# A change to a kernel

A Trainium2 kernel in Tile. Each change is traced through the code before it is run; then its result is given, and at the end why.

## The reference

~~~python
import numpy as np
import jax
import jax.numpy as jnp
def _softmax(x, axis=-1):
    return jax.nn.softmax(x, axis=axis)
def _gelu(x):
    return jax.nn.gelu(x, approximate=True)
def _silu(x):
    return jax.nn.silu(x)
def _sigmoid(x):
    return jax.nn.sigmoid(x)
def _layernorm(x, axis=-1, eps=1e-05):
    m = jnp.mean(x, axis=axis, keepdims=True)
    v = jnp.var(x, axis=axis, keepdims=True)
    return (x - m) / jnp.sqrt(v + eps)
def _scatter_add(tgt, idx, src, axis=0):
    return tgt.at[idx].add(src)
def _segment_sum(src, seg, n):
    return jax.ops.segment_sum(src, seg, n)
kernel_name = 'mk_cond_seq_d1_seqx_r2_a43de0'
def setup_inputs(seed: int=0):
    np.random.seed(seed)
    _w = jnp.asarray
    def _rec_inputs():
        import jax
        import jax.numpy as jnp
        _rk = jax.random.key(seed)
        x = 1.648e-05 + 1 * jax.random.normal(jax.random.fold_in(_rk, 1), (16, 512, 512), jnp.float32)
        _lenS = 512 - jax.random.randint(jax.random.fold_in(_rk, 7), (16,), 0, max(1, 512 // 4) + 1, jnp.int32)
        _lenS2 = 512 - jax.random.randint(jax.random.fold_in(_rk, 8), (16,), 0, max(1, 512 // 4) + 1, jnp.int32)
        cond_1024 = 0.00191187 + 0.999416 * jax.random.normal(jax.random.fold_in(_rk, 11), (16, 512), jnp.float32)
        _validS = jnp.arange(512)[None, :] < _lenS[:, None]
        _validS2 = jnp.arange(512)[None, :] < _lenS2[:, None]
        _causal = jnp.tril(jnp.ones((512, 512), dtype=bool))
        mask_BxSxSx11_ik0 = jnp.where(jnp.ones((16, 512, 512, 11), dtype=bool), 0, 1).astype(jnp.int32)
        return (x, cond_1024, mask_BxSxSx11_ik0)
    x, cond_1024, mask_BxSxSx11_ik0 = _rec_inputs()
    def _L0_cond_setup():
        import jax, jax.numpy as jnp
        import numpy as np
        NONGT = 20
        H = 16
        NEG = -9000000000000000.0
        def _gat_attention(self_feat, cond_adj, label_bias, Wq, bq, Wk, bk, Wout, bout):
            B, N, F = self_feat.shape
            ng = min(NONGT, N)
            dh = F // H
            kv = self_feat[:, :ng]
            qh = (self_feat @ Wq.T + bq).reshape(B, N, H, dh)
            kh = (kv @ Wk.T + bk).reshape(B, ng, H, dh)
            aff = jnp.einsum('bnhd,bmhd->bnhm', qh, kh) * (1.0 / np.sqrt(dh))
            mask = cond_adj[:, :, None, :] > 0
            aff = jnp.where(mask, aff, NEG) + label_bias[:, :, None, :]
            w = jax.nn.softmax(aff, axis=-1)
            out_t = jnp.einsum('bnhm,bmf->bnhf', w, kv)
            out = jnp.einsum('bnhf,hgf->bnhg', out_t, Wout) + bout.reshape(H, F // H)
            return out.reshape(B, N, F)
        def _forward(v, q, adj, W_self, b_self, w_bias, b_bias, Wq, bq, Wk, bk, Wout, bout):
            adj_f = adj.astype(jnp.float32)
            exp_v = v
            row_zero = exp_v.sum(-1) == 0
            q_exp = jnp.where(row_zero[..., None], 0.0, q[:, None, :])
            vcq = jnp.concatenate([exp_v, q_exp], axis=-1)
            self_feat = vcq @ W_self.T + b_self
            output = self_feat
            for d in range(2):
                A = adj_f if d == 0 else jnp.swapaxes(adj_f, 1, 2)
                A = A[:, :, :NONGT, :]
                cond = A.sum(-1)
                vb = A @ w_bias + b_bias
                output = output + _gat_attention(self_feat, cond, vb, Wq[d], bq[d], Wk[d], bk[d], Wout[d], bout[d])
            rel = jax.nn.relu(output)
            return exp_v + rel
        key = jax.random.key(seed)
        ks = jax.random.split(key, 8)
        B, N, L, F, Q = (128, 36, 11, 512, 512)
        IN = F + Q
        s = 0.02
        return {'v': jax.random.normal(ks[0], (B, N, F), jnp.float32), 'q': jax.random.normal(ks[1], (B, Q), jnp.float32), 'adj': jax.random.randint(ks[2], (B, N, N, L), 0, 2, jnp.int32), 'W_self': jax.random.normal(ks[3], (F, IN), jnp.float32) * s, 'b_self': jnp.zeros((F,), jnp.float32), 'w_bias': jax.random.normal(ks[4], (L,), jnp.float32) * s, 'b_bias': jnp.zeros((), jnp.float32), 'Wq': jax.random.normal(ks[5], (2, F, F), jnp.float32) * s, 'bq': jnp.zeros((2, F), jnp.float32), 'Wk': jax.random.normal(ks[6], (2, F, F), jnp.float32) * s, 'bk': jnp.zeros((2, F), jnp.float32), 'Wout': jax.random.normal(ks[7], (2, H, F // H, F), jnp.float32) * s, 'bout': jnp.zeros((2, F), jnp.float32)}
    _L0_cond_all = _L0_cond_setup()
    _L0_cond_in = {k: v for k, v in _L0_cond_all.items() if k in ('W_self', 'b_self', 'w_bias', 'b_bias', 'Wq', 'bq', 'Wk', 'bk', 'Wout', 'bout')}
    del _L0_cond_all
    return {'x': x, 'cond_1024': cond_1024, 'mask_BxSxSx11_ik0': mask_BxSxSx11_ik0, 'L0_cond_W_self': _L0_cond_in['W_self'], 'L0_cond_b_self': _L0_cond_in['b_self'], 'L0_cond_w_bias': _L0_cond_in['w_bias'], 'L0_cond_b_bias': _L0_cond_in['b_bias'], 'L0_cond_Wq': _L0_cond_in['Wq'], 'L0_cond_bq': _L0_cond_in['bq'], 'L0_cond_Wk': _L0_cond_in['Wk'], 'L0_cond_bk': _L0_cond_in['bk'], 'L0_cond_Wout': _L0_cond_in['Wout'], 'L0_cond_bout': _L0_cond_in['bout']}
def reference(x, cond_1024, mask_BxSxSx11_ik0, L0_cond_W_self, L0_cond_b_self, L0_cond_w_bias, L0_cond_b_bias, L0_cond_Wq, L0_cond_bq, L0_cond_Wk, L0_cond_bk, L0_cond_Wout, L0_cond_bout):
    import jax
    import jax.numpy as jnp
    def _L0_cond_ref(v, q, adj, W_self, b_self, w_bias, b_bias, Wq, bq, Wk, bk, Wout, bout):
        import jax, jax.numpy as jnp
        import numpy as np
        NONGT = 20
        H = 16
        NEG = -9000000000000000.0
        def _gat_attention(self_feat, cond_adj, label_bias, Wq, bq, Wk, bk, Wout, bout):
            B, N, F = self_feat.shape
            ng = min(NONGT, N)
            dh = F // H
            kv = self_feat[:, :ng]
            qh = (self_feat @ Wq.T + bq).reshape(B, N, H, dh)
            kh = (kv @ Wk.T + bk).reshape(B, ng, H, dh)
            aff = jnp.einsum('bnhd,bmhd->bnhm', qh, kh) * (1.0 / np.sqrt(dh))
            mask = cond_adj[:, :, None, :] > 0
            aff = jnp.where(mask, aff, NEG) + label_bias[:, :, None, :]
            w = jax.nn.softmax(aff, axis=-1)
            out_t = jnp.einsum('bnhm,bmf->bnhf', w, kv)
            out = jnp.einsum('bnhf,hgf->bnhg', out_t, Wout) + bout.reshape(H, F // H)
            return out.reshape(B, N, F)
        def _forward(v, q, adj, W_self, b_self, w_bias, b_bias, Wq, bq, Wk, bk, Wout, bout):
            adj_f = adj.astype(jnp.float32)
            exp_v = v
            row_zero = exp_v.sum(-1) == 0
            q_exp = jnp.where(row_zero[..., None], 0.0, q[:, None, :])
            vcq = jnp.concatenate([exp_v, q_exp], axis=-1)
            self_feat = vcq @ W_self.T + b_self
            output = self_feat
            for d in range(2):
                A = adj_f if d == 0 else jnp.swapaxes(adj_f, 1, 2)
                A = A[:, :, :NONGT, :]
                cond = A.sum(-1)
                vb = A @ w_bias + b_bias
                output = output + _gat_attention(self_feat, cond, vb, Wq[d], bq[d], Wk[d], bk[d], Wout[d], bout[d])
            rel = jax.nn.relu(output)
            return exp_v + rel
        return _forward(v, q, adj, W_self, b_self, w_bias, b_bias, Wq, bq, Wk, bk, Wout, bout)
    x = _L0_cond_ref(x, cond_1024, mask_BxSxSx11_ik0, L0_cond_W_self, L0_cond_b_self, L0_cond_w_bias, L0_cond_b_bias, L0_cond_Wq, L0_cond_bq, L0_cond_Wk, L0_cond_bk, L0_cond_Wout, L0_cond_bout)
    return x
_drawn_inputs = setup_inputs
def setup_inputs(seed=0):
    import zlib
    import numpy as np
    out = dict(_drawn_inputs(seed))
    spreads = {'L0_cond_b_self': (0.0, 0.1),
     'L0_cond_bq': (0.0, 0.1),
     'L0_cond_bk': (0.0, 0.1),
     'L0_cond_bout': (0.0, 0.1)}
    factors = {}
    for name, (base, spread) in spreads.items():
        noise = np.random.default_rng([zlib.crc32(name.encode()), seed]).standard_normal(out[name].shape)
        drawn = base * np.exp(spread * noise) if base else spread * noise
        out[name] = jnp.asarray(drawn.astype(out[name].dtype))
    for name, factor in factors.items():
        out[name] = (out[name] * factor).astype(out[name].dtype)
    return out
~~~

## The kernel

This version passes the check below. Parts that the changes do not touch are left out, as marked.

~~~python
from contextlib import ExitStack
import concourse.bass as bass
import concourse.tile as tile
from concourse import mybir
from concourse._compat import with_exitstack
F32 = mybir.dt.float32
I32 = mybir.dt.int32
AF = mybir.ActivationFunctionType
ALU = mybir.AluOpType
AX = mybir.AxisListType
P = 128
NEG = -9000000000000000.0
# ... lines 13 to 33 left out
):
    nc = tc.nc
    B, F, N = xT.shape
    NG, L = adj.shape[3], adj.shape[4]
    H, DH = 16, 32
    C = F // P
    HL = P // DH
    NT = N // P
    BM = B * NG
    S = 2 * NG
    W = H * S
    ND = NG - 1
    WD = H * 2 * ND
    R = P // HL
    HN = (N - NG) // 2
    SCALE = float(1.0 / DH**0.5)
    PSUM = bass.MemoryType.PSUM
    DRAM = bass.MemoryType.DRAM
    const = ctx.enter_context(tc.tile_pool(name="const", bufs=1))
    dram = ctx.enter_context(tc.tile_pool(name="dram", bufs=1, space=DRAM))
    late = ctx.enter_context(tc.tile_pool(name="late", bufs=1))
    load = ctx.enter_context(tc.tile_pool(name="load", bufs=2))
    sfp = ctx.enter_context(tc.tile_pool(name="sfp", bufs=3))
    msk = ctx.enter_context(tc.tile_pool(name="msk", bufs=2))
    ps_s = ctx.enter_context(tc.tile_pool(name="ps_s", bufs=2, space=PSUM))
    acc = {}
    def bank(name, at=None):
# ... lines 61 to 64 left out
    ws_s = const.tile([P, 4, 2, F // 2], F32, name="ws_s")
    qw = const.tile([P, C, B], F32, name="qw")
    qwD = const.tile([P, 2, B], F32, name="qwD")
    bo = const.tile([P, C], F32, name="bo")
    wb_sb = const.tile([P, L], F32, name="wb_sb")
    bb_sb = const.tile([P, 1], F32, name="bb_sb")
    kvn = const.tile([P, C, BM], F32, name="kvn")
    g0 = const.tile([P, C, WD], F32, tag="g", name="g0")
    zero = const.tile([P, HL * 2 * DH], F32, name="zero")
    cq_d = dram.tile([B, H, 2, NG], F32, name="cq_d")
    EARLY = 5
    parts_of = ((0, EARLY), (EARLY, B))
    vw_d = [dram.tile([2, C, (hi - lo) * NG, P], F32, name=f"vw_d{lo}") for lo, hi in parts_of]
    bd_d = [dram.tile([C, hi - lo, 32, HL, 2, DH], F32, name=f"bd_d{lo}") for lo, hi in parts_of]
    g_d = dram.tile([C * C, P, B - 2, WD // C], F32, name="g_d")
    g1_d = dram.tile([C * C, P, WD // C], F32, name="g1_d")
    nz_d = dram.tile([B, N], F32, name="nz_d")
# ... lines 82 to 88 stand in the diff
            tc.add_manual_dep(one.ins, other.ins.name, info, reason="loads in turn")
    def load_x(b, ks=range(C), ins=None):
        if ks[0] == 0:
            if b % 4 == 3:
                t = late.tile([P, B, HL, 2, ND], F32, tag="st", name=f"x{b}").rearrange("p b h d m -> p (b h d m)")
                xs[b] = t[:, : C * N].rearrange("p (c n) -> p c n", c=C)
            else:
                xs[b] = load.tile([P, C, N], F32, tag=f"x{b % 4}", name=f"x{b}", bufs=1)
        at = slice(ks[0], ks[-1] + 1)
        behind(nc.sync.dma_start(xs[b][:, at], xT[b].rearrange("(c p) n -> p c n", p=P)[:, at]), ins)
    def load_xn(b, h, ins=None, js=slice(0, 2)):
        if js.start == 0:
            xns[b, h] = load.tile([P, 2, F], F32, tag="xn", name=f"xn{b}_{h}")
        rows = xn[b].rearrange("(p h j) f -> p h j f", h=2, j=2)[:, h]
        behind(nc.sync.dma_start(xns[b, h][:, js], rows[:, js]), ins)
    def load_adj(b, h, ins=None, ts=slice(0, 2)):
# ... lines 105 to 108 left out
    def load_cq(b, ins=None):
        cqs[b] = load.tile([P, 2, HL, S], F32, tag="cq", name=f"cq{b}")
# ... lines 111 to 115 left out
    def load_keys(b, ks=range(C), ins=None):
        if ks[0] == 0:
            gs[b] = (gp if b % 2 else const).tile([P, C, WD], F32, tag="g", name=f"g{b}", bufs=1)
        src = g1_d if b == 1 else g_d[:, :, b - 2]
        at = slice(C * ks[0], C * (ks[-1] + 1))
        to = gs[b].rearrange("p c (a w) -> p (c a) w", a=C)[:, at]
        behind(nc.sync.dma_start(to, src.rearrange("x p w -> p x w")[:, at]), ins)
    def load_values(b, ins=None):
        vds[b] = gp.tile([P, 2, HL, 2, DH], F32, tag="vd", name=f"vd{b}", bufs=1)
        for a in range(HL):
            of = bd_d[b >= EARLY][a // 2 * 2 : a // 2 * 2 + 2, b if b < EARLY else b - EARLY]
            behind(nc.sync.dma_start(
                vds[b][bass.ts(a, R)].rearrange("p c e i g -> p c (e i g)"), of.rearrange("c r e i g -> r c (e i g)")
            ), ins if a == 0 else None)
# ... lines 130 to 135 left out
    def clear_rest(n, ins):
        rows = (B - EARLY) * 8
        to = bd_d[1][n // 2].rearrange("b r e i g -> (b r) (e i g)").rearrange("(n p) w -> p n w", p=rows)
# ... lines 139 to 141 left out
    def blocks(n):
        found = []
        bb = bd_d[n].rearrange("c b r e i g -> (c b) r e i g")
        vv = vw_d[n].rearrange("d c (b m) (e g) -> d (c b) m e g", m=NG, e=HL)
        for e in range(HL):
            for i in range(2):
                j = (e * S) // 32 + i
                for d in range(2):
                    lo = max(e * S + d * NG, 32 * j)
                    hi = min(e * S + (d + 1) * NG, 32 * j + 32)
                    if lo < hi:
                        m, r = lo - e * S - d * NG, lo - 32 * j
                        found.append((bb[:, r : r + hi - lo, e, i], vv[d, :, m : m + hi - lo, e]))
        return found
    def clears(b):
        at = cleared.count(b)
# ... lines 158 to 160 left out
    def spill(n, queue=nc.sync):
        for _ in range(n):
            queue.dma_start(*copies.pop(0))
    def row_sum(b, j):
        if j == 0:
            rss[b] = msk.tile([P, 4], F32, tag="rs", name=f"rs{b}")
        t = xns[b, j // 2]
        nc.scalar.activation(t[:, j % 2], t[:, j % 2], AF.Identity, accum_out=rss[b][:, j : j + 1])
    def row_mask(b, queue=nc.sync):
# ... lines 170 to 173 left out
        nzs[b] = load.tile([P, N], F32, tag="nz", name=f"nz{b}")
# ... lines 175 to 181 left out
        ps = bank(f"ps_nz{b}")
        for a in range(HL):
            nc.tensor.matmul(ps[bass.ts(a, R), :N], ones[:, :R], rss[b], start=True, stop=True)
        nzs[b] = load.tile([P, N], F32, tag="nz", name=f"nz{b}")
# ... lines 186 to 188 left out
        s1, s2, s3, s4 = (ws_s[:, i] for i in range(4))
# ... lines 190 to 193 left out
    def half(l):
        return slice(NG + l * HN, NG + (l + 1) * HN)
# ... lines 196 to 205 left out
        one, two = {
            1: lambda: (x_block(b, 0, 1), x_block(b, 0, 0)),
            2: lambda: (x_block(b, 1, 1), sums[b, 1]),
            3: lambda: (x_block(b, 1, 1), x_block(b, 0, 1)),
            4: lambda: (x_block(b, 1, 0), sums[b, 2]),
        }[n]()
        done["xsum"] = nc.gpsimd.tensor_sub(t, one, two)
    def product(b, n):
# ... lines 214 to 229 left out
        for i in range(2):
            for k in range(2):
                for a in range(HL):
                    at = i * P + a * R
                    if isinstance(w, tuple):
                        lhs = ws_v[:, 2 * w[1] + k, bass.ds(w[0] * F // 2 + at, R)]
                    else:
                        lhs = ws_s[:, w, k, bass.ds(at, R)]
                    if n in (2, 3, 5):
                        to = parts[b, "d" if n == 2 else "c"][bass.ts(a, R), bass.ts(i, HN)]
                        start = k == 0 if n == 2 else (n, i, k) == (5, 0, 0)
                        stop = k == 1 if n == 2 else (n, i, k) == (3, 1, 1)
                    else:
                        to = parts[b, "a"][i][bass.ts(a, R), :HN]
                        start, stop = (n, k) == (1, 0), (n, k) == (4, 1)
                    nc.tensor.matmul(to, lhs, x[:, k], start=start, stop=stop, skip_group_check=n != 2)
    def partial(b, f, l):
        to = block(b, f, l)
# ... lines 248 to 258 left out
    def new_self(b):
        sfs[b] = sfp.tile([P, C, N], F32, tag="sf", name=f"sf{b}")
        nc.scalar.copy(sfs[b][:, :, :NG], kvn[:, :, bass.ts(b, NG)])
    def mask_mul(b, h, labels=range(11)):
        a = adjs[b, h].rearrange("p t (m l) -> p (t m) l", l=L)
        if labels[0] == 0:
            prods[b, h] = (msk if h == 0 or b == 0 else xsum).tile(
                [P, 2 * S, L + 1], F32, tag="prod", name=f"prod{b}_{h}", bufs=1
            )
        p = prods[b, h]
        if b == 0:
            nc.scalar.copy(p[:, :, :L], a)
            nc.gpsimd.tensor_mul(p[:, :, :L], p[:, :, :L], wb_sb.unsqueeze(1).to_broadcast([P, 2 * S, L]))
        else:
            for l in labels:
                nc.scalar.activation(p[:, :, l], a[:, :, l], AF.Identity, scale=wb_sb[:, l : l + 1])
    def mask_count(b, h):
        a = adjs[b, h]
        cond = msk.tile([P, 2 * S], F32, tag="cond", name=f"cond{b}_{h}")
        nc.vector.tensor_reduce(cond, a.rearrange("p t (m l) -> p (t m) l", l=L), AX.X, ALU.add)
        nc.gpsimd.tensor_scalar(prods[b, h][:, :, L], cond, 0.0, NEG, ALU.is_le, ALU.mult)
    def mask_sum(b, h):
        add = conds[b, h] = msk.tile([P, 2 * S], F32, tag="add", name=f"add{b}_{h}")
        done["masks"] = nc.vector.tensor_reduce(add, prods.pop((b, h)), AX.X, ALU.add)
        adds[b, h] = msk.tile([P, HL, S], F32, tag=f"both{h}", name=f"both{b}_{h}")
    def mask_spread(b, h, quarters=range(4)):
        add = conds[b, h]
        for a in quarters:
            p, u = bass.ts(a // 2, P // 2), a % 2
            done["spread"] = nc.scalar.copy(
                adds[b, h][p].rearrange("p (t u) m -> p t u m", u=2)[:, :, u],
                add[bass.ts(u, P // 2)].rearrange("p (t m) -> p t m", t=2),
            )
    def key_block(b, f, c):
# ... lines 293 to 299 stand in the diff
            1: lambda: (ksums[b, 1], key_block(b, 0, 1), key_block(b, 0, 0)),
            2: lambda: (ksums[b, 2], key_block(b, 1, 1), ksums[b, 1]),
# ... lines 302 to 330 stand in the diff
                    )
    def score_product(b, n):
        of, keys, to = {
            1: lambda: (feat_block(b, 0, 0), key_block(b, 0, 0), "a"),
            2: lambda: (feat_block(b, 1, 0), key_block(b, 1, 0), "d"),
            3: lambda: (fsums[b, 2], key_block(b, 1, 1), "c"),
            4: lambda: (feat_block(b, 1, 1), ksums[b, 2], "a"),
            5: lambda: (fsums[b, 1], ksums[b, 1], "c"),
# ... lines 339 to 345 stand in the diff
        return adds[b, l].unsqueeze(2).to_broadcast([P, HL, HL, S])
    def split(t):
        return t.rearrange("p g (h m) -> p g h m", m=S)
    def seed_a(b):
        terms[b, "a"] = pair(f"ps_a{b}", b)
        nc.scalar.activation(wide(terms[b, "a"]), by_key(cqs[b], 0), AF.Copy)
    def seed_d(b):
        terms[b, "d"] = pair(f"ps_d{b}", b + 1)
        nc.scalar.activation(split(wide(terms[b, "d"])), by_node(b, 0), AF.Copy)
# ... lines 355 to 360 stand in the diff
        nc.gpsimd.tensor_sub(cqD[b], c1, c0)
    def new_block(b, c, l):
        t = weighs[b, c, l] = soft.tile([P, HL, HL * S], F32, tag="w", name=f"w{b}_{c}{l}", bufs=4)
        return t
    def taken(b, c, l, ins=None):
        behind(nc.scalar.activation(new_block(b, c, l), wide(terms[b, "a"]), AF.Copy), ins)
    def masked(b, c, l):
        t = split(weighs[b, c, l])
        done["masked"] = nc.gpsimd.tensor_add(t, t, by_node(b, l))
    def lowered(b):
        done["lowered"] = nc.vector.tensor_add(
            split(new_block(b, 1, 0)), split(wide(terms[b, "a"])), by_node(b, 0)
        )
    def joined_with(b, key, c, l):
        t = weighs[b, c, l]
        done["mixed"] = nc.vector.tensor_add(t, wide(terms[b, key]), t)
    def heads(t):
        return t.rearrange("p g (h m) -> p (g h) m", m=NG)
    per = HL * H // 2
    def weigh(b, c, l):
        f = heads(weighs[b, c, l])
        mx = soft.tile([P, per], F32, tag="mx", name=f"mx{b}_{c}{l}")
        nc.vector.tensor_reduce(mx, f, AX.X, ALU.max)
        done["weigh"] = nc.vector.tensor_sub(f, f, mx.unsqueeze(2).to_broadcast([P, per, NG]))
    def expo(b, c, l):
        t = weighs[b, c, l]
        done["exp"] = nc.scalar.activation(t, t, AF.Exp)
    def total(b, c, l):
        sm = smalls[b, c, l] = soft.tile([P, per], F32, tag="sm", name=f"sm{b}_{c}{l}")
        nc.vector.tensor_reduce(sm, heads(weighs[b, c, l]), AX.X, ALU.add)
        done["sum"] = nc.vector.reciprocal(sm, sm)
    def normal(b, c, l):
        f = heads(weighs[b, c, l])
        done["normal"] = nc.gpsimd.tensor_mul(
            f, f, smalls.pop((b, c, l)).unsqueeze(2).to_broadcast([P, per, NG])
        )
    def turn(b, c, l):
        if b not in wts:
# ... lines 399 to 424 stand in the diff
        return t[:, a // 2 * 2 : a // 2 * 2 + 2].rearrange("p c (n u r) -> p c u n r", u=2, r=R)[:, :, a % 2]
    def finish(b, a):
# ... lines 427 to 455 stand in the diff
            2: ((0, 1), lambda: x_block(b, 1, 0)),
            3: (3, lambda: x_block(b, 1, 1)),
            4: ((1, 1), lambda: sums[b, 2]),
            5: (0, lambda: sums[b, 1]),
            6: (1, lambda: sums[b, 2]),
# ... lines 461 to 463 left out
        for i in range(2):
            for k in range(2):
                for a in range(HL):
                    at = i * P + a * R
                    if isinstance(w, tuple):
                        lhs = ws_v[:, 2 * w[1] + k, bass.ds(w[0] * F // 2 + at, R)]
# ... lines 470 to 476 stand in the diff
        if n < 4:
            sums[b, n] = xsum.tile([P, 2, HN], F32, tag=f"t{n}", name=f"t{b}_{n}")
        to, one, two = {
            1: lambda: (sums[b, 1], x_block(b, 0, 1), x_block(b, 0, 0)),
            2: lambda: (sums[b, 2], x_block(b, 1, 1), sums[b, 1]),
# ... lines 482 to 484 left out
        done["xsum"] = nc.gpsimd.tensor_sub(to, one, two)
    def self_copy(b, f, l):
        done["copied"] = nc.scalar.activation(block(b, f, l), feed(b, 0), AF.Copy)
    def self_join(b, f, l):
        done["joined"] = nc.vector.tensor_add(block(b, f, l), feed(b, 1), block(b, f, l))
    def self_lift(b):
# ... lines 491 to 497 stand in the diff
        wo_sb = sp.tile([P, 2, C, F], F32, name="wo_sb")
        khD = sp.tile([P, 2 * C, B * ND], F32, name="khD")
        kvT = sp.tile([P, C, BM], F32, name="kvT")
        q_sb = sp.tile([P, C, B], F32, name="q_sb")
        sel = sp.tile([P, B], F32, name="sel")
# ... lines 503 to 507 left out
        bqbd = sp.tile([P, 2, C, DH], F32, name="bqbd")
        ones = sp.tile([P, P], F32, name="ones")
        br_sb = sp.tile([P, F], F32, name="br_sb")
        ws_q = load.tile([P, C, F], F32, tag="x2", name="ws_q", bufs=1)
        wk_sb = [sfp.tile([P, C, F], F32, tag="sf", name=f"wk{d}") for d in range(2)]
        kvD = sfp.tile([P, C, N], F32, tag="sf", name="kvD")[:, :, : B * ND]
        with tc.tile_pool(name="setup_k", bufs=1) as sk:
# ... lines 515 to 518 left out
            ps_q = ps_s.tile([P, 2, 512], F32, tag="s0", name="ps_q4", bufs=1)
# ... lines 520 to 580 left out
            ps = ps_s.tile([P, 2, 512], F32, tag="s1", name="ps_q", bufs=1)
# ... lines 582 to 626 left out
                t = msk.tile([P, H * S], F32, tag="full", name=f"bqt{d}{c}")[:, :F]
# ... lines 628 to 638 left out
        with tc.tile_pool(name="setup_g", bufs=3) as sg:
# ... lines 640 to 675 left out
                    v = msk.tile([P, H * S], F32, tag="full", name=f"v{t}{ds[0]}")[:, :F]
# ... lines 677 to 686 left out
            def keys(runs):
# ... lines 688 to 699 left out
                for fc, hg, d, lo, hi in runs:
# ... lines 701 to 712 left out
                    if d == 1 and hi == B:
                        to, of = g0[:, fc, bass.ts(hg, WD // C)], st[:, 0].rearrange("p h d m -> p (h d m)")
# ... lines 715 to 748 left out
            first = None
# ... lines 750 to 753 left out
            for n, runs in enumerate(bursts):
# ... lines 755 to 766 left out
                first = n if first is None else first
# ... lines 768 to 781 left out
                if n == 9:
                    row_sums(1)
                    copies = blocks(0)
                if n > 13:
                    spill(1, nc.gpsimd)
# ... lines 787 to 792 left out
                if n == 14:
                    mask_mul(0, 1)
                if n == 15:
                    mask_count(0, 1)
    accs = ctx.enter_context(tc.tile_pool(name="ps_loop", bufs=1, space=PSUM))
    soft = ctx.enter_context(tc.tile_pool(name="soft", bufs=2))
# ... lines 799 to 825 stand in the diff
                    f(*args)
            score_product(b, 1)
            if further:
                load_xn(b + 2, 0)
            if more:
                load_keys(b + 1, range(1))
                load_adj(b + 1, 1, None, slice(0, 1))
            key_sum(b, 2)
            for q in range(2):
                at(two, finish, b - 2, q)
            at(two, store, b - 2, 0)
            if more:
                load_keys(b + 1, range(1, 2))
                feed_a(b + 1)
                self_sum(b + 1, 1)
            taken(b, 0, 0)
            if more:
# ... lines 843 to 848 stand in the diff
                expo(b - 1, 0, 1)
# ... lines 850 to 856 stand in the diff
                load_adj(b + 1, 1, None, slice(1, 2))
                load_keys(b + 1, range(2, 4))
# ... lines 859 to 865 stand in the diff
            weigh(b, 0, 0)
            if more:
                new_self(b + 1)
                self_copy(b + 1, 0, 0)
                mask_mul(b + 1, 0, range(4, 7))
            if one:
                total(b - 1, 0, 1)
                normal(b - 1, 0, 1)
            at(more, self_product, b + 1, 2)
            expo(b, 0, 0)
            seed_c(b)
            if more:
# ... lines 878 to 883 stand in the diff
            total(b, 0, 0)
            normal(b, 0, 0)
# ... lines 886 to 910 stand in the diff
            score_product(b, 5)
            joined_with(b, "c", 1, 1)
            weigh(b, 1, 1)
            if more:
                self_product(b + 1, 7)
                self_sum(b + 1, 4)
# ... lines 917 to 923 stand in the diff
                self_join(b + 1, 1, 1)
            if further:
                if b == 0:
                    for j in range(4):
                        row_sum(2, j)
                row_mask(b + 2)
                load_nz(b + 2)
# ... lines 931 to 936 stand in the diff
            if one:
                new_outs(b - 1)
                seed_out(b - 1, 2)
                seed_out(b - 1, 3)
            if more:
                self_product(b + 1, 4)
                self_copy(b + 1, 1, 0)
# ... lines 944 to 991 stand in the diff
    from concourse.bass_utils import run_bass_kernel_spmd
    given = {k: np.asarray(v) for k, v in inputs.items()}
    x = given["x"]
    mask = given["mask_BxSxSx11_ik0"]
    w = {k[len("L0_cond_"):]: v for k, v in given.items() if k.startswith("L0_cond_")}
    B, N, F = x.shape
    NG = 20
    def chunked(a):
        return np.moveaxis(a.reshape(*a.shape[:-1], F // P, P), -1, 0)
    host = {
        "xT": x.transpose(0, 2, 1),
        "xn": x,
        "xkvT": x[:, :NG].reshape(B * NG, F).T,
        "qT": chunked(given["cond_1024"]).transpose(0, 2, 1),
        "adj": np.stack([mask[:, :, :NG], mask[:, :NG].transpose(0, 2, 1, 3)], axis=2),
# ... lines 1007 to 1029 left out
~~~

## The check

Each version is built for the chip and then run in the instruction-level simulator with its race detector on. The run must end, and the outputs must be finite and agree with the reference within bounds. A version can fail by a data race, a semaphore race, a deadlock, NaN or inf, wrong values, a read of memory that it has not written, or a refusal by the build. The simulator fills memory that was never written with NaN and refuses most reads of bytes that still belong to an earlier tile. Tile gives a tile its slot at its first write; tiles of one tag take their slots in the order in which the code first writes them, while other ready work may be reordered; a deadlock over slots is found when the kernel is built.

## Change 1, to the kernel above

~~~diff
--- before.py
+++ after.py
@@ -82,7 +82,7 @@
     xs, xns, rss, adjs, nzs, sfs, cqs, gs, vds = {}, {}, {}, {}, {}, {}, {}, {}, {}
     adds, fulls, wts, outs, held, conds, prods = {}, {}, {}, [], [None] * 3, {}, {}
     sums, parts, done, cleared = {}, {}, {}, []
-    ksums, fsums, terms, weighs, smalls, cqD, nzD, outsum, outt = {}, {}, {}, {}, {}, {}, {}, {}, {}
+    ksums, fsums, terms, weighs, smalls, cqD, nzD, outsum, outt, whole = {}, {}, {}, {}, {}, {}, {}, {}, {}, {}
     def behind(one, other):
         if other is not None:
             info = mybir.DependencyInfo(mybir.DependencyClass.Sync, mybir.DependencyReason.DATA)
@@ -293,7 +293,7 @@
         return gs[b].rearrange("p k (q c w) -> p k q c w", q=2, c=2)[:, 2 * f : 2 * f + 2, :, c]
     def feat_block(b, f, l):
         return sfs[b][:, 2 * f : 2 * f + 2, bass.ts(l, N // 2)]
-    def key_sum(b, n):
+    def key_sum(b, n, engine=nc.gpsimd):
         if n < 3:
             ksums[b, n] = xsum.tile([P, 2, 2, WD // HL], F32, tag=f"k{n}", name=f"k{b}_{n}")
         to, one, two = {
@@ -302,29 +302,29 @@
             3: lambda: (key_block(b, 0, 1), key_block(b, 1, 1), key_block(b, 0, 1)),
             4: lambda: (ksums[b, 2], key_block(b, 1, 0), ksums[b, 2]),
         }[n]()
-        done["ksum"] = nc.gpsimd.tensor_sub(to, one, two)
-    def feat_sum(b, n):
+        done["ksum"] = engine.tensor_sub(to, one, two)
+    def feat_sum(b, n, engine=nc.gpsimd):
         if n < 4:
             fsums[b, n] = xsum.tile([P, 2, N // 2], F32, tag=f"f{n}", name=f"f{b}_{n}")
         if n == 1:
-            nc.gpsimd.tensor_add(fsums[b, 1], feat_block(b, 0, 1), feat_block(b, 1, 1))
+            engine.tensor_add(fsums[b, 1], feat_block(b, 0, 1), feat_block(b, 1, 1))
             return
         to, one, two = {
             2: lambda: (fsums[b, 2], fsums[b, 1], feat_block(b, 0, 0)),
             3: lambda: (fsums[b, 3], feat_block(b, 0, 0), feat_block(b, 0, 1)),
             4: lambda: (fsums[b, 2], feat_block(b, 1, 0), fsums[b, 2]),
         }[n]()
-        done["fsum"] = nc.gpsimd.tensor_sub(to, one, two)
+        done["fsum"] = engine.tensor_sub(to, one, two)
     def pair(name, n):
         return ps_s.tile([P, HL, N // 2], F32, tag=f"s{n % 2}", name=name, bufs=1)
     def wide(t):
         return t[:, :, : HL * S]
-    def score_terms(bank, of, keys, ks, first=0):
-        for g in range(HL):
+    def score_terms(slot, of, keys, ks, first=0, groups=range(4)):
+        for g in groups:
             for k in ks:
                 for a in range(HL):
                     nc.tensor.matmul(
-                        bank[bass.ts(a, R), g, : HL * S].rearrange("p (h m) -> p h m", m=NG)[:, :, 1:],
+                        slot(g)[bass.ts(a, R), : HL * S].rearrange("p (h m) -> p h m", m=NG)[:, :, 1:],
                         of(k)[:, bass.ds(first + g * 2 * R + a % 2 * R, R)],
                         keys(k, a // 2).rearrange("p (h m) -> p h m", m=ND),
                         start=False, stop=k == ks[-1], skip_group_check=True,
@@ -339,7 +339,7 @@
             6: lambda: (fsums[b, 2], ksums[b, 2], "a"),
             7: lambda: (fsums[b, 3], key_block(b, 0, 1), "a"),
         }[n]()
-        score_terms(terms[b, to], lambda k: of[:, k], lambda k, q: keys[:, k, q], range(2))
+        score_terms(lambda g: terms[b, to][:, g], lambda k: of[:, k], lambda k, q: keys[:, k, q], range(2))
     def by_key(t, c):
         return t[:, c].rearrange("p h m -> p (h m)").unsqueeze(1).to_broadcast([P, HL, HL * S])
     def by_node(b, l):
@@ -355,6 +355,46 @@
     def seed_c(b):
         terms[b, "c"] = accs.tile([P, HL, N // 2], F32, tag="c", name=f"ps_c{b}")
         nc.scalar.activation(wide(terms[b, "c"]), cqD[b].unsqueeze(1).to_broadcast([P, HL, HL * S]), AF.Copy)
+    def full_block(b, c, l):
+        t = (msk, xsum)[c].tile([P, 2 * S, L + 1], F32, tag="prod", name=f"full{b}_{c}{l}", bufs=1)
+        t = whole[c, l] = t.rearrange("p m l -> p (m l)")[:, : HL * HL * S].rearrange("p (g w) -> p g w", g=HL)
+        nc.gpsimd.tensor_add(split(t), cqs[b][:, c].unsqueeze(1).to_broadcast([P, HL, HL, S]), by_node(b, l))
+    def seed_block(b, c, l, tiles):
+        terms[c, l] = tiles
+        n = HL // len(tiles)
+        for i, t in enumerate(tiles):
+            nc.scalar.activation(t[:, :, : HL * S], whole[c, l][:, bass.ts(i, n)], AF.Copy)
+    def plain_scores(b, c, l, groups=range(4)):
+        n = HL // len(terms[c, l])
+        score_terms(
+            lambda g: terms[c, l][g // n][:, g % n], lambda k: sfs[b][:, k, bass.ts(l, N // 2)],
+            lambda k, q: gs[b][:, k].rearrange("p (q c w) -> p q c w", q=2, c=2)[:, q, c], range(C), groups=groups,
+        )
+    def weigh_plain(b, c, l, i=0):
+        t = terms[c, l][i]
+        n = t.shape[1]
+        if i == 0:
+            new_block(b, c, l)
+        f = t[:, :, : HL * S].rearrange("p g (h m) -> p g h m", m=NG)
+        mx = soft.tile([P, n, per // HL], F32, tag="mx", name=f"mx{b}_{c}{l}{i}")
+        nc.vector.tensor_reduce(mx, f, AX.X, ALU.max)
+        at = weighs[b, c, l][:, bass.ts(i, n)]
+        nc.vector.tensor_sub(
+            at.rearrange("p g (h m) -> p g h m", m=NG), f, mx.unsqueeze(3).to_broadcast([P, n, per // HL, NG])
+        )
+        nc.scalar.activation(at, at, AF.Exp)
+    def total_part(b, c, l, i):
+        f = weighs[b, c, l][:, bass.ts(i, 2)].rearrange("p g (h m) -> p (g h) m", m=NG)
+        sm = smalls[i] = soft.tile([P, per // 2], F32, tag="sm", name=f"sm{b}_{c}{l}{i}")
+        nc.vector.tensor_reduce(sm, f, AX.X, ALU.add)
+        nc.vector.reciprocal(sm, sm)
+    def normal_part(b, c, l, i, engine):
+        f = weighs[b, c, l][:, bass.ts(i, 2)].rearrange("p g (h m) -> p (g h) m", m=NG)
+        engine.tensor_mul(f, f, smalls.pop(i).unsqueeze(2).to_broadcast([P, per // 2, NG]))
+    def turn_part(b, c, l, i):
+        nc.vector.transpose(
+            wts[b][:, c, l, bass.ts(i, W // 2)], weighs[b, c, l][:, bass.ts(i, 2)].rearrange("p g w -> p (g w)")
+        )
     def key_bias(b):
         cqD[b] = msk.tile([P, HL * S], F32, tag="cqD", name=f"cqD{b}", bufs=1)
         c0, c1 = (cqs[b][:, c].rearrange("p h m -> p (h m)") for c in range(2))
@@ -399,26 +439,26 @@
             wts[b] = work.tile([P, 2, 2, W], F32, tag="wt", name=f"wt{b}")
         nc.vector.transpose(wts[b][:, c, l], weighs.pop((b, c, l)).rearrange("p g w -> p (g w)"))
     def new_outs(b):
-        outsum[b] = (
-            accs.tile([P, 2, 512], F32, tag="f", name=f"ps_o{b}_0"), accs.tile([P, 2, 512], F32, tag="c", name=f"ps_o{b}_1")
+        two = accs.tile([P, 2, 512], F32, tag="c", name=f"ps_o{b}_1")
+        outsum[b] = [accs.tile([P, 512], F32, tag=f"f{i}", name=f"ps_o{b}_0{i}") for i in range(2)]
+        outsum[b] += [two[:, i] for i in range(2)]
+    def seed_out(b, q):
+        to = outsum[b][q].rearrange("p (c n r) -> p c n r", c=2, r=R)
+        nc.scalar.activation(
+            to, spread_out(sfs[b], q), AF.Identity, bias=bo[:, q : q + 1]
         )
-    def seed_out(b, q):
-        to = outsum[b][q // 2].rearrange("p u (c n r) -> p c u n r", c=2, r=R)[:, q % 2]
-        nc.scalar.activation(
-            to, sfs[b][:, q].rearrange("p (n u r) -> p u n r", u=2, r=R), AF.Identity, bias=bo[:, q : q + 1]
-        )
-    def attend(b):
+    def attend(b, spans=((0, 0, 2), (1, 0, 2))):
         vd = vds[b].rearrange("p c e i g -> p c (e i g)")
         for at, n, j in ((1, 2, 1), (5, 2, 3), (0, 1, 0), (3, 1, 2), (4, 1, 2), (7, 1, 4)):
-            for c in range(2):
+            for c, lo, hi in spans:
                 for a in range(HL):
                     r = bass.ts(a, R)
                     nc.tensor.matmul(
-                        outsum[b][a // 2][bass.ds(at // 2 * DH, n * DH), a % 2, bass.ts(c, N // 2)].rearrange(
+                        outsum[b][a][bass.ds(at // 2 * DH, n * DH), bass.ds(c * N // 2 + lo * P, (hi - lo) * P)].rearrange(
                             "p (n r) -> p n r", r=R
                         ),
                         vd[r, c, bass.ds(at * DH, n * DH)],
-                        wts[b][r, c].rearrange("p l (g w) -> p (l g) w", g=HL)[:, :, bass.ts(j, 32)],
+                        wts[b][r, c, lo:hi].rearrange("p l (g w) -> p (l g) w", g=HL)[:, :, bass.ts(j, 32)],
                         start=False, stop=n == 1, skip_group_check=True,
                     )
     def spread_out(t, a):
@@ -427,29 +467,44 @@
         if a == 0:
             outt[b] = work.tile([P, C, N], F32, tag="o", name=f"o{b}", bufs=1)
         done["out", a] = nc.vector.scalar_tensor_tensor(
-            spread_out(outt[b], a), outsum[b][a // 2][:, a % 2].rearrange("p (c n r) -> p c n r", c=2, r=R), 0.0,
+            spread_out(outt[b], a), outsum[b][a].rearrange("p (c n r) -> p c n r", c=2, r=R), 0.0,
             spread_out(xs[b], a), ALU.max, ALU.add,
         )
+    def relieve(b, a):
+        if a == 0:
+            outt[b] = work.tile([P, C, N], F32, tag="o", name=f"o{b}", bufs=1)
+        to = spread_out(outt[b], a)
+        nc.scalar.activation(to, outsum[b][a].rearrange("p (c n r) -> p c n r", c=2, r=R), AF.Relu)
+        nc.gpsimd.tensor_add(to, to, spread_out(xs[b], a))
+    def end(b, a, c, lo, hi, engine):
+        to, of = (spread_out(t, a)[:, c, bass.ds(lo * 4, (hi - lo) * 4)] for t in (outt[b], xs[b]))
+        ps = outsum[b][a][:, bass.ds(c * N // 2 + lo * P, (hi - lo) * P)].rearrange("p (n r) -> p n r", r=R)
+        if engine is nc.vector:
+            nc.vector.scalar_tensor_tensor(to, ps, 0.0, of, ALU.max, ALU.add)
+        else:
+            nc.scalar.activation(to, ps, AF.Relu)
+            nc.gpsimd.tensor_add(to, to, of)
     def store(b, q, queue=nc.sync):
         for c in range(q, q + 2):
             queue.dma_start(out[b, bass.ts(c, P)], outt[b][:, c])
     def feed_a(b):
-        t = parts[b] = accs.tile([P, 2, 512], F32, tag="f", name=f"ps_f{b}")
+        t = accs.tile([P, 512], F32, tag="f0", name=f"ps_f{b}_0")
+        parts[b] = [t, accs.tile([P, 512], F32, tag="f1", name=f"ps_f{b}_1")]
         for i in range(2):
-            nc.scalar.activation(t[:, 0, bass.ts(i, HN)], nzs[b][:, half(0)], AF.Copy, scale=qw[:, 2 + i, b : b + 1])
+            nc.scalar.activation(t[:, bass.ts(i, HN)], nzs[b][:, half(0)], AF.Copy, scale=qw[:, 2 + i, b : b + 1])
     def feed_d(b):
         for i in range(2):
             nc.scalar.activation(
-                parts[b][:, 1, bass.ts(i, HN)], nzs[b][:, half(0)], AF.Copy, scale=qwD[:, i, b : b + 1]
+                parts[b][1][:, bass.ts(i, HN)], nzs[b][:, half(0)], AF.Copy, scale=qwD[:, i, b : b + 1]
             )
     def flag_difference(b):
         nzD[b] = xsum.tile([P, HN], F32, tag="nzD", name=f"nzD{b}")
         nc.gpsimd.tensor_sub(nzD[b], nzs[b][:, half(1)], nzs[b][:, half(0)])
     def feed_c(b):
         for i in range(2):
-            nc.scalar.activation(parts[b][:, 1, bass.ts(i, HN)], nzD[b], AF.Copy, scale=qw[:, 2 + i, b : b + 1])
+            nc.scalar.activation(parts[b][1][:, bass.ts(i, HN)], nzD[b], AF.Copy, scale=qw[:, 2 + i, b : b + 1])
     def feed(b, j):
-        return parts[b][:, j, : 2 * HN].rearrange("p (i n) -> p i n", i=2)
+        return parts[b][j][:, : 2 * HN].rearrange("p (i n) -> p i n", i=2)
     def self_product(b, n):
         w, x = {
             1: ((0, 0), lambda: x_block(b, 0, 0)),
@@ -470,7 +525,7 @@
                     else:
                         lhs = ws_s[:, w, k, bass.ds(at, R)]
                     nc.tensor.matmul(
-                        parts[b][bass.ts(a, R), int(n in (2, 3, 5)), bass.ts(i, HN)], lhs, x[:, k],
+                        parts[b][n in (2, 3, 5)][bass.ts(a, R), bass.ts(i, HN)], lhs, x[:, k],
                         start=False, stop=k == 1, skip_group_check=True,
                     )
     def self_sum(b, n):
@@ -491,7 +546,7 @@
         for i in range(2):
             nc.vector.scalar_tensor_tensor(
                 block(b, 0, 1)[:, i], nzs[b][:, half(1)], qwD[:, i, b : b + 1],
-                parts[b][:, 0, bass.ts(i, HN)], ALU.mult, ALU.add,
+                parts[b][0][:, bass.ts(i, HN)], ALU.mult, ALU.add,
             )
     with tc.tile_pool(name="setup", bufs=1) as sp, tc.tile_pool(name="ps_acc", bufs=4, space=PSUM) as acc["pool"]:
         wq_sb = sp.tile([P, 2, C, F], F32, name="wq_sb")
@@ -799,27 +854,25 @@
     gp = ctx.enter_context(tc.tile_pool(name="gp", bufs=1))
     xsum = ctx.enter_context(tc.tile_pool(name="xsum", bufs=1))
     work = ctx.enter_context(tc.tile_pool(name="work", bufs=2))
-    def clean(t, n):
+    def clean(pool, tag):
         flat = zero.bitcast(mybir.dt.bfloat16)
-        for i in range(2):
-            to = t[:, i] if n == 2 else t.rearrange("p (i g) n -> p i (g n)", i=2)[:, i]
-            nc.tensor.matmul(to, flat[:, :P], flat, start=True, stop=True)
+        t = pool.tile([P, 2 - tag.startswith("f"), 512], F32, tag=tag, name=f"clean_{tag}", bufs=1)
+        for i in range(t.shape[1]):
+            nc.tensor.matmul(t[:, i], flat[:, :P], flat, start=True, stop=True)
     with tc.manual_schedule():
         gs[0] = g0
-        clean(ps_s.tile([P, HL, N // 2], F32, tag="s0", name="clean_s0", bufs=1), 4)
-        clean(ps_s.tile([P, HL, N // 2], F32, tag="s1", name="clean_s1", bufs=1), 4)
-        for tag in "fc":
-            clean(accs.tile([P, 2, 512], F32, tag=tag, name=f"clean_{tag}"), 2)
+        for pool, tag in ((ps_s, "s0"), (ps_s, "s1"), (accs, "c"), (accs, "f0"), (accs, "f1")):
+            clean(pool, tag)
         load_adj(1, 0)
         mask_sum(0, 1)
         seed_a(0)
         seed_d(0)
         mask_spread(0, 1)
-        key_sum(0, 1)
-        key_sum(0, 3)
-        feat_sum(0, 1)
-        feat_sum(0, 2)
-        for b in range(B):
+        key_sum(0, 1, nc.vector)
+        key_sum(0, 3, nc.vector)
+        feat_sum(0, 1, nc.vector)
+        feat_sum(0, 2, nc.vector)
+        for b in range(B - 1):
             one, two, more, further = b > 0, b > 1, b + 1 < B, b + 2 < B
             def at(yes, f, *args):
                 if yes:
@@ -843,6 +896,7 @@
                 feed_d(b + 1)
                 self_sum(b + 1, 2)
             key_bias(b)
+            at(more, flag_difference, b + 1)
             score_product(b, 2)
             if one:
                 weigh(b - 1, 0, 1)
@@ -850,7 +904,11 @@
             for q in range(2, 4):
                 at(two, finish, b - 2, q)
             at(two, store, b - 2, 2)
+            at(one, turn, b - 1, 1, 0)
             clears(b)
+            if b in (3, 4, 5):
+                copies = copies or blocks(1)
+                spill(1)
             if further:
                 load_xn(b + 2, 1)
             if more:
@@ -859,7 +917,6 @@
                 if b == 0:
                     nc.sync.dma_start(g_d[C * C - 1], stages[C - 1, C - 1][:, 2:])
                 mask_mul(b + 1, 0, range(0, 4))
-                flag_difference(b + 1)
             feat_sum(b, 3)
             at(more, self_product, b + 1, 1)
             joined_with(b, "d", 0, 0)
@@ -878,6 +935,8 @@
                 self_join(b + 1, 0, 0)
                 feed_c(b + 1)
                 self_sum(b + 1, 3)
+                if b == 0:
+                    spill(4, nc.gpsimd)
                 mask_mul(b + 1, 0, range(7, 11))
             if further:
                 load_x(b + 2, range(2))
@@ -886,25 +945,26 @@
             score_product(b, 6)
             at(one, load_values, b - 1)
             clears(b)
+            if b in (3, 4, 5):
+                spill(1)
             lowered(b)
             at(one, turn, b - 1, 0, 1)
             at(more, self_product, b + 1, 6)
             at(more, self_lift, b + 1)
+            at(more, mask_count, b + 1, 0)
             turn(b, 0, 0)
+            if b == 0:
+                spill(2, nc.gpsimd)
             if further:
                 load_x(b + 2, range(2, 4))
             if 0 < b and further:
                 for j in range(4):
                     row_sum(b + 2, j)
-            key_sum(b, 4)
-            feat_sum(b, 4)
-            if b == 0:
-                spill(6, nc.gpsimd)
             score_product(b, 7)
             taken(b, 1, 1)
             masked(b, 1, 1)
+            feat_sum(b, 4)
             if more:
-                mask_count(b + 1, 0)
                 mask_sum(b + 1, 0)
                 mask_mul(b + 1, 1, range(0, 7))
                 load_cq(b + 1)
@@ -917,7 +977,9 @@
                 self_copy(b + 1, 1, 1)
                 mask_mul(b + 1, 1, range(7, 11))
             expo(b, 1, 1)
+            key_sum(b, 4)
             if more:
+                at(further, key_sum, b + 1, 1)
                 mask_spread(b + 1, 0)
                 mask_count(b + 1, 1)
                 self_product(b + 1, 5)
@@ -931,6 +993,7 @@
                 load_adj(b + 2, 0)
             total(b, 1, 1)
             normal(b, 1, 1)
+            at(further, key_sum, b + 1, 3)
             score_product(b, 3)
             joined_with(b, "c", 1, 0)
             weigh(b, 1, 0)
@@ -944,48 +1007,114 @@
             expo(b, 1, 0)
             turn(b, 1, 1)
             at(more, self_product, b + 1, 3)
+            if b in (3, 4, 5):
+                spill(1)
             at(one, seed_out, b - 1, 0)
-            at(more, self_join, b + 1, 0, 1)
+            if more:
+                self_join(b + 1, 0, 1)
+                if further:
+                    feat_sum(b + 1, 1)
+                    feat_sum(b + 1, 2)
+                else:
+                    full_block(b + 1, 0, 0)
             total(b, 1, 0)
-            normal(b, 1, 0)
             at(one, seed_out, b - 1, 1)
             score_product(b, 4)
             at(one, attend, b - 1)
             taken(b, 0, 1)
             masked(b, 0, 1)
+            normal(b, 1, 0)
             if more:
                 mask_sum(b + 1, 1)
-                seed_a(b + 1)
-                seed_d(b + 1)
+                if further:
+                    seed_a(b + 1)
+                    seed_d(b + 1)
+                else:
+                    full_block(b + 1, 1, 0)
+                    seed_block(b + 1, 0, 0, [pair(f"ps_a{b + 1}", b + 1)])
+                    seed_block(b + 1, 1, 0, [pair(f"ps_d{b + 1}", b)])
                 mask_spread(b + 1, 1)
-                key_sum(b + 1, 1)
-                key_sum(b + 1, 3)
-                feat_sum(b + 1, 1)
-                feat_sum(b + 1, 2)
-            turn(b, 1, 0)
             clears(b)
             if b in (3, 4, 5):
-                copies = copies or blocks(1)
-                spill(4)
+                spill(1)
         b = B - 1
+        o = b - 1
+        plain_scores(b, 0, 0)
+        for q in range(2):
+            finish(b - 2, q)
+        store(b - 2, 0)
+        weigh(o, 0, 1)
+        expo(o, 0, 1)
+        for q in range(2, 4):
+            relieve(b - 2, q)
+        store(b - 2, 2)
+        turn(o, 1, 0)
+        full_block(b, 0, 1)
+        plain_scores(b, 1, 0)
+        weigh_plain(b, 0, 0)
+        total(o, 0, 1)
+        normal(o, 0, 1)
+        full_block(b, 1, 1)
+        total(b, 0, 0)
+        normal(b, 0, 0)
+        seed_block(b, 0, 1, [pair("ps_l", 1)])
+        turn(o, 0, 1)
+        plain_scores(b, 0, 1)
+        weigh_plain(b, 1, 0)
+        turn(b, 0, 0)
+        total(b, 1, 0)
+        normal(b, 1, 0)
+        seed_block(
+            b, 1, 1, [accs.tile([P, 2, N // 2], F32, tag=f"f{i}", name=f"ps_e{i}", bufs=1) for i in range(2)]
+        )
+        load_values(o)
+        outsum[o] = [t[:, i] for t in (
+            accs.tile([P, 2, 512], F32, tag="c", name=f"ps_o{o}_0"), ps_s.tile([P, 2, 512], F32, tag="s0", name=f"ps_o{o}_1", bufs=1),
+        ) for i in range(2)]
         for q in range(4):
-            finish(b - 1, q)
+            seed_out(o, q)
+        attend(o)
+        load_values(b)
+        plain_scores(b, 1, 1, range(2))
+        weigh_plain(b, 0, 1)
+        turn(b, 1, 0)
+        for q in range(4):
+            relieve(o, q)
             if q % 2:
-                store(b - 1, q - 1)
-        weigh(b, 0, 1)
-        expo(b, 0, 1)
+                store(o, q - 1)
         total(b, 0, 1)
         normal(b, 0, 1)
-        turn(b, 0, 1)
-        load_values(b)
-        new_outs(b)
+        plain_scores(b, 1, 1, range(2, 4))
+        weigh_plain(b, 1, 1, 0)
+        outsum[b] = [t[:, i] for t in (
+            accs.tile([P, 2, 512], F32, tag="c", name=f"ps_o{b}_0"), ps_s.tile([P, 2, 512], F32, tag="s1", name=f"ps_o{b}_1", bufs=1),
+        ) for i in range(2)]
         for q in range(4):
             seed_out(b, q)
-        attend(b)
-        for q in range(4):
-            finish(b, q)
-            if q % 2:
-                store(b, q - 1)
+        turn(b, 0, 1)
+        attend(b, ((0, 0, 2), (1, 0, 1)))
+        total_part(b, 1, 1, 0)
+        normal_part(b, 1, 1, 0, nc.gpsimd)
+        weigh_plain(b, 1, 1, 1)
+        turn_part(b, 1, 1, 0)
+        total_part(b, 1, 1, 1)
+        normal_part(b, 1, 1, 1, nc.vector)
+        turn_part(b, 1, 1, 1)
+        attend(b, ((1, 1, 2),))
+        outt[b] = const.tile([P, C, WD], F32, tag="g", name=f"o{b}", bufs=1)[:, :, :N]
+        out_b = out[b].rearrange("(c p) n -> p c n", p=P)
+        def send(queue, c, lo, hi):
+            queue.dma_start(out_b[:, c, lo * 256 : hi * 256], outt[b][:, c, lo * 256 : hi * 256])
+        for p in range(2):
+            for a in (2 * p, 2 * p + 1):
+                end(b, a, 0, 0, 2, nc.scalar)
+                end(b, a, 1, 0, 1, nc.scalar)
+            send(nc.sync, 2 * p, 0, 2)
+            send(nc.sync, 2 * p + 1, 0, 1)
+        for p in range(2):
+            for a in (2 * p, 2 * p + 1):
+                end(b, a, 1, 1, 2, nc.vector)
+            send((nc.scalar, nc.sync)[p], 2 * p + 1, 1, 2)
 def kernel(**inputs):
     import numpy as np
     import concourse.bacc as bacc
~~~

### Trace

1. The diff, in order.
 - `whole` dict is added.
 - `key_sum` and `feat_sum` take an engine.
 - `score_terms` takes `slot(g)` and `groups`.
 - `full_block` (tag `prod`), `seed_block`, `plain_scores`, `weigh_plain`, `total_part`, `normal_part` and `turn_part` serve the last batch.
 - `new_outs`: tag `f` becomes one-bank `f0`, `f1`; `outsum[b]` becomes four one-bank views.
 - `seed_out` and `attend` index those views; `attend` gets spans.
 - `finish`, `relieve`, `end` evacuate them.
 - `feed_a/d/c`, `feed`, `self_product`, `self_lift` use `parts[b][0]` and `[1]`.
 - `clean` is rewritten for five tags.
 - Loop runs to `B - 1`; sums, turns and spills move; a new tail handles o = 14 and b = 15.

2. PSUM space. `s0`, `s1` and `c` are each 4 KiB per partition, two banks each, six in all; `f0` and `f1` add one each. The total is 8 banks, exactly full, and every later tile of those tags has the same size: [P,4,256], [P,2,512], or [P,512] and [P,2,256] for `f0`/`f1`.

3. Are the written-bits set everywhere before the `start=False` matmuls? `2 - tag.startswith("f")` is 1 for f tags and 2 otherwise. `zero` has 256 fp32 columns, 512 as bf16, so each `nc.tensor.matmul(t[:, i], flat[:, :P], flat, start=True...)` covers one full bank over 128 partitions. All eight banks get their bits, and the Trainium skill's PSUM page says ScalarE writes leave them alone. Seeds followed by adding matmuls work, in the tail's `s0`/`s1` output tiles too.

4. Slot turnover in the loop. `seed_out(b-1, 2)` and `(.., 3)` first write tag `c` after `joined_with(b, "c", 1, 0)` has read ps_c. Product 4 and `self_copy(b+1, 1, 0)` use `parts[0]` before `seed_out(b-1, 0)` takes `f0`. Product 3 fills `parts[1]`, `self_join(b+1, 0, 1)` reads it, and only then does `seed_out(b-1, 1)` take `f1`. Next trip, `finish` 0 and 1 precede `feed_a`, and `finish` 2 and 3 precede `seed_c`. No cycle appears.

5. `full_block`. HL·HL·S is 640 columns of the 960 in a `prod` tile. `full_block(15,0,0)` comes after `mask_sum(15,0)`, `mask_spread(15,0)` and `load_cq(15)`; `full_block(15,1,0)` comes after `mask_sum(15,1)` frees the xsum `prod`. The `(.,1)` blocks follow the seeds that read the `(.,0)` ones. GpSimd operands are all SBUF. Writers precede reads.

6. Score slots of batch 15. `pair(ps_a15, 15)` is `s1`, last read as ps_d14; `pair("ps_d15", 14)` is `s0`, last read by `taken(14,0,1)`. The later `ps_l` on `s1` follows `weigh_plain(b,0,0)`, and `ps_o14_1` on `s0` follows `weigh_plain(b,1,0)`. In order.

7. Spills. `blocks(1)` finds three pieces for each of four e, 12 in all. New calls give four per trip over b = 3, 4, 5: 12, finished before `load_values(5)` at b = 6. Batch 0 gives 4 + 2 = 6 as before. Whether a clear remains after the earlier first spill depends on left-out lines of `clears`; that stays undecided.

8. Who owns which part of `outsum`? Take `attend`: target `outsum[b][a]`, columns `c*N//2...`, weights from `vd[r, c, ...]` on rows of group a. `load_values` puts chunks `a // 2 * 2` and +1 of `bd_d` on group a. So view a holds feature chunks 2(a//2)+c for c = 0, 1, at node parity u = a % 2. `finish` agrees: it stores view a through `spread_out(outt[b], a)`, whose slice is chunks `a // 2 * 2 : a // 2 * 2 + 2` with `[:, :, a % 2]`.

9. Does `seed_out` put the right data there? Old form: `outsum[b][q // 2].rearrange("p u (c n r) -> p c u n r")[:, q % 2]` takes chunk q for both u, input `sfs[b][:, q]`, bias `bo[:, q : q + 1]`. Index q is a feature chunk and the bias column matches it.
 New form: `outsum[b][q]` with `spread_out(sfs[b], q)`, shapes [P,2,8,32] on both sides. The self features go to the right places. The bias is still `bo[:, q : q + 1]`, one column for both chunks of the view.

10. By hand.
 - q = 0: chunks 0 and 1, u = 0, both get bo column 0; chunk 1 needs column 1.
 - q = 1: chunks 0 and 1, u = 1, both get column 1; chunk 0 needs column 0.
 - q = 2: chunk 3 at u = 0 gets column 2. q = 3: chunk 2 at u = 1 gets column 3.
 Half of all elements of every batch take a neighbouring chunk's bias.

11. Could `bo` be uniform over chunks, or corrected later? It is `[P, C]` with no changed loader, and the old form used column q for chunk q. `finish`, `relieve` and `end` only do relu and add x. The reference adds `bout` of shape (2, 512), and `setup_inputs` redraws it with spread 0.1; the sum over both directions has spread about 0.14, so from `bout` alone a swapped column errs by about 0.2 before relu. Outputs are of order 1, so this is several percent over the whole tensor, far beyond rounding. Nothing compensates.

12. Remaining tail. `weigh_plain` max tile is [P,n,8] with 8·20 = 160 columns. `turn_part` writes 320 of W = 640. `load_values(b)` follows `attend(o)` on the one `vd` slot. `w` has at most four live blocks. `outt[15]` takes tag `g` in const, 608 ≥ 512 columns, after batch 14's keys. `end` covers c = 0 whole and c = 1 in halves, each after its `attend` span. No missing writer found.

13. Weighing. Slots, bits and readers hold in the printed lines; the clear order is unseen. The bias column in `seed_out` is certain on every schedule and finite. The forecast is a completed run whose outputs disagree with the reference in half their elements.

Verdict before the run: it gives wrong values (chance of passing: 4 in 100).

### Result

The version gave wrong values.

~~~text
output 0 (16, 512, 512): relative error 1.036e-01 (under 2e-2 is asked for); farthest at (2, 259, 455): 2.2883849143981934 for 3.0299038887023926
~~~

## Trying a fix

Step 10 found this fault, and step 9 the line `bias=bo[:, q : q + 1]`. In (2, 259, 455), feature 455 lies in chunk 3 and node 259 has u = 0, so view 2 gives it `bo` column 2 instead of 3. Each chunk needs its own column.

~~~diff
--- before.py
+++ after.py
@@ -445,7 +445,8 @@
     def seed_out(b, q):
         to = outsum[b][q].rearrange("p (c n r) -> p c n r", c=2, r=R)
-        nc.scalar.activation(
-            to, spread_out(sfs[b], q), AF.Identity, bias=bo[:, q : q + 1]
-        )
+        of = spread_out(sfs[b], q)
+        for c in range(2):
+            k = q // 2 * 2 + c
+            nc.scalar.activation(to[:, c], of[:, c], AF.Identity, bias=bo[:, k : k + 1])
     def attend(b, spans=((0, 0, 2), (1, 0, 2))):
         vd = vds[b].rearrange("p c e i g -> p c (e i g)")
~~~

Each call now seeds two halves of 256 columns with `bo` columns 2(q // 2) and 2(q // 2) + 1, matching the chunks in `spread_out`. The halves fill the bank, the tiles and slots stay the same, and both writes still precede `attend`. The risks are that ScalarE gains one activation per call, and that a smaller fault in the tail hid behind the relative error of 1.036e-01. The run should pass. Chance of passing: 88 in 100.

The patched version passed the check.

The pass confirms that this one hunk was enough and that the rest of change 1, its tail and moved spills included, holds in the check; the patched version was not run on a chip. It cures the fault and gives up one part of the change, the single activation per view: each call now issues two. It adds no ordering edge by hand. The printed lines show no other place with this slip.

## Why change 1 failed

The deciding rule comes from the code, and the Trainium skill's ScalarE page has it too: a `[128,1]` bias is one value per partition, the same for every column that the instruction writes. Here each feature chunk has its own column of `bo`, so one biased instruction may cover only one chunk. Before the change each `seed_out` call covered chunk q alone, at both parities, and that kept `bo[:, q : q + 1]` right. A chip would add the same wrong column, so its results would be wrong too (not run).

The trace in hindsight. The forecast before the run was right, by the real cause. Steps 9 and 10 decided it, and both hold: the views, their chunks and the columns that they receive recount correctly, and so does the half of all elements.

The recount also holds for 8 banks, 640 of 960 columns, 12 pieces spilled over three trips, and 608 columns for `WD`. Step 11 expected "several percent"; the measured error was about ten.

Step 7 left open the order of `clears` against the earlier first spill, which rests on left-out lines. The patched version keeps those spills, the loop and the tail as change 1 wrote them, so its pass bears out that order and the slot order of steps 4 and 6. No second fault showed.

To carry over. When the region that one instruction covers is cut differently, as here from one feature chunk at both parities to two chunks at one parity, check every operand indexed by the old loop variable, the `[P, 1]` bias included, by writing out what each region holds.
